# A change to a kernel

A Trainium2 kernel in raw Bass. Each change is traced through the code before it is run; then its result is given, and at the end why.

## The inputs

From the reference program:

~~~python
kernel_name = 'mk_seq_postln_d1_jaxref_r8_f10af3'
~~~

The reference program's inputs, by name, type and shape:

~~~text
L0_attn_x: float32 [4, 512, 128]
L0_attn_W_qkv: float32 [384, 128]
L0_attn_W_out: float32 [128, 128]
L0_ffn_gate_w: float32 [64, 128]
L0_ffn_gate_bias: float32 [64]
L0_ffn_Wg: float32 [64, 88, 128]
L0_ffn_Wu: float32 [64, 88, 128]
L0_ffn_Wd: float32 [64, 128, 88]
L0_ffn_Sg: float32 [176, 128]
L0_ffn_Su: float32 [176, 128]
L0_ffn_Sd: float32 [128, 176]
~~~

## The kernel

This version passes the check below. Parts that the changes do not touch are left out, as marked.

~~~python
from contextlib import ExitStack
import concourse.bass as bass
from concourse import mybir
TOK, E = 2048, 128
BATCH, SEQ = 4, 512
HEADS, HD = 16, 8
P = 128
NT = TOK // P
TPB = SEQ // P
NE, INTER = 64, 88
SHARED = 2 * INTER
GROUPS, TOPK, TOPG = 8, 8, 4
GE = NE // GROUPS
RSCALE = 2.5
SC = -(-SHARED // P)
RPC = P // NE
RC = INTER // RPC
NCH = SC + RC
SLOTS = 4
ROUNDS = RC // SLOTS
QB = TOK // 512
HA = HD + 1
HP = HA * HD
THIRDS = ((0, 6), (6, 5), (11, 5))
CW = 3 * P
NONE = -3.0e38
C_CAUSAL = 0
C_BMASK = C_CAUSAL + P
C_IDENT = C_BMASK + HEADS * HA
C_END = C_IDENT + P
def build(nc, x_tok, x_t, w_qkv, w_out, gate_w, gate_bias, w_chunks, consts, out):
    f32 = mybir.dt.float32
    f32r = mybir.dt.float32r
    ALU = mybir.AluOpType
    ACT = mybir.ActivationFunctionType
    AX = mybir.AxisListType
    ds = bass.ds
    ctx = ExitStack()
    with ctx:
        def sb(name, shape, dt=f32):
            return ctx.enter_context(nc.sbuf_tensor(name, shape, dt))
        def sem(name):
            return ctx.enter_context(nc.semaphore(name))
# ... lines 44 to 52 left out
        ident = cst[:, C_IDENT:C_IDENT + P]
# ... lines 54 to 81 left out
        sc = sb("sc", [P, TPB, NE])
# ... lines 83 to 90 left out
        gtop = sb("gtop", [P, TPB, GROUPS])
        gtake = sb("gtake", [P, TPB, GROUPS])
        gleft = sb("gleft", [P, TPB, GROUPS])
        gm = sb("gm", [P, TPB * GROUPS])
        sg4 = sb("sg4", [P, TPB * GROUPS, GE])
        top = sb("top", [P, TPB, TOPK])
        left = sb("left", [P, TPB, NE])
        wt = sb("wt", [P, TPB, NE])
        wsum = sb("wsum", [P, 3, TPB])
        rwd = sb("rwd", [P, TPB, NE, RPC])
        rt = sb("rt", [P, TOK])
        raw = sb("raw", [P, SLOTS, CW])
        wh = sb("wh", [P, SLOTS, CW], f32r)
        wl = sb("wl", [P, SLOTS, CW], f32r)
        ug = sb("ug", [P, 4, 512])
        hh = sb("hh", [P, 4, 512])
        hhi = sb("hhi", [P, 4, 512], f32r)
        hlo = sb("hlo", [P, 4, 512], f32r)
        osb = sb("osb", [P, QB, 512])
        bns2 = sb("bns2", [P, NT, 6])
        mv2 = sb("mv2", [P, NT, 2])
        vare2 = sb("vare2", [P, NT])
        std2 = sb("std2", [P, NT])
        rstd2 = sb("rstd2", [P, NT])
        shift2 = sb("shift2", [P, NT])
        yo = xtok
        bank = [ctx.enter_context(nc.psum_tensor(f"bank{i}", [P, 512], f32)) for i in range(8)]
# ... lines 118 to 120 left out
        bbk = bank[7]
# ... lines 122 to 135 left out
        s_vev = sem("s_vev")
# ... lines 137 to 165 left out
        s_lg = sem("s_lg")
        s_sig = sem("s_sig")
        s_sfc = sem("s_sfc")
        s_grp = sem("s_grp")
        s_rch = sem("s_rch")
        s_settled = sem("s_settled")
        s_rw = sem("s_rw")
        s_rtt = sem("s_rtt")
        s_idr = sem("s_idr")
        s_rte = sem("s_rte")
# ... lines 176 to 188 left out
        s_bn2 = sem("s_bn2")
        s_mv2 = sem("s_mv2")
        s_va2 = sem("s_va2")
        s_sd2 = sem("s_sd2")
        s_rs2 = sem("s_rs2")
        s_sh2 = sem("s_sh2")
        s_yo = sem("s_yo")
        s_out = sem("s_out")
        FIRST, SECOND, INNER, LAST = range(4)
        block = ctx.enter_context(nc.Block())
        @block.sync
        def _(sp):
            def load_x(t, b, c):
                sp.dma_start(xt[:, c, :], x_t[:, ds(t * P, P)]).then_inc(s_xt[c], 16)
            for c in range(3):
                load_x(c, 0, c)
            sp.dma_start(cst[:, :], consts).then_inc(s_cst, 16)
            load_x(3, 0, 3)
            sp.dma_start(wo[:, :], w_out).then_inc(s_small, 16)
            sp.dma_start(gw[:, :], gate_w).then_inc(s_small, 16)
            sp.dma_start(bias[:, :], gate_bias).then_inc(s_small, 16)
            sp.dma_start(xtok[:, :, :], x_tok).then_inc(s_xtok, 16)
            for ci in range(SLOTS):
                sp.dma_start(raw[:, ci, :], w_chunks[ci]).then_inc(s_raw[ci], 16)
            with sp.Fori(1, BATCH) as b:
                for c in range(4):
                    sp.wait_ge(s_proj, 4 * b + c - 3)
                    load_x(4 * b + c, b, c)
            def load_chunk(ci, k):
                sp.wait_ge(s_wh, ci - SLOTS + 1)
                sp.wait_ge(s_wl, ci - SLOTS + 1)
                sp.dma_start(raw[:, k, :], w_chunks[ds(ci, 1)].rearrange("a p n -> p (a n)"))\
                  .then_inc(s_raw[k], 16)
            with sp.Fori(1, NCH // SLOTS) as i:
                for k in range(SLOTS):
                    load_chunk(SLOTS * i + k, k)
            for k in range(NCH % SLOTS):
                load_chunk(NCH - NCH % SLOTS + k, k)
            for n in range(QB):
                sp.wait_ge(s_yo, 4 * (n + 1))
                sp.dma_start(out[:, 4 * n:4 * n + 4, :], yo[:, 4 * n:4 * n + 4, :]).then_inc(s_out, 16)
            sp.wait_ge(s_out, 16 * QB)
        @block.gpsimd
        def _(pool):
# ... lines 233 to 235 left out
            def outer(t, c, k):
                pool.wait_ge(s_fea, t + 1)
                pool.wait_ge(s_vev, t + 1)
                nc.gpsimd.tensor_tensor(
                    pr[:, k], fea[:, c, E:2 * E].rearrange("p (h d) -> p h d", h=HEADS).unsqueeze(2)
                    .to_broadcast([P, HEADS, HA, HD]),
                    vaug[:, c].unsqueeze(3).to_broadcast([P, HEADS, HA, HD]), ALU.mult).then_inc(s_pr, 1)
            def pairs(t, k):
                pool.wait_ge(s_qs, 3 * t + 3)
                v = qs[:, k].rearrange("p h a d -> p (h a) d")
                nc.gpsimd.tensor_tensor(hs[:, k], v[:, :, 0:HD // 2], v[:, :, HD // 2:HD], ALU.add)\
                    .then_inc(s_hs, 1)
            def finish(b):
                pool.wait_ge(s_x1te, b + 1)
                pool.wait_ge(s_x1h, b + 1)
                nc.gpsimd.tensor_tensor(x1tl[:, ds(512 * b, 512)], x1ts[:, :],
                                        x1th[:, ds(512 * b, 512)].bitcast(f32), ALU.subtract)\
                    .then_inc(s_x1l, 1)
            def biased(b):
                pool.wait_ge(s_sig, b + 1)
                nc.gpsimd.tensor_tensor(sfc[:, :, :].rearrange("p (t g) e -> p t (g e)", t=TPB), sc[:, :, :],
                                        bias[:, :].unsqueeze(1).to_broadcast([P, TPB, NE]), ALU.add)\
                    .then_inc(s_sfc, 1)
            def slot(b, c, kind):
                t = 4 * b + c
                if not (kind == LAST and c >= 2):
                    outer(t + 2, (c + 2) % 4, c % 2)
                if not (kind == LAST and c == 3):
                    pairs(t + 1, (c + 1) % 2)
                if c == 2 and kind != FIRST:
                    finish(b - 1)
                    biased(b - 1)
            outer(0, 0, 0)
            outer(1, 1, 1)
            pairs(0, 0)
            pool.wait_ge(s_small, 48)
            for c in range(4):
                slot(0, c, FIRST)
            slot(1, 0, SECOND)
            with pool.Fori(1, BATCH - 1) as b:
                for c in (1, 2, 3):
                    slot(b, c, INNER)
                slot(b + 1, 0, INNER)
            for c in (1, 2, 3):
                slot(BATCH - 1, c, LAST)
            def split_weights(ci, k):
                pool.wait_ge(s_wh, ci + 1)
                nc.gpsimd.tensor_tensor(wl[:, k, :], raw[:, k, :], wh[:, k, :].bitcast(f32),
                                        ALU.subtract).then_inc(s_wl, 1)
            def chunk(ci, j, last=False):
                for n in range(QB):
                    if n == 1 and not last:
                        split_weights(ci + 1, (j + 1) % SLOTS)
                    pool.wait_ge(s_hhi, 4 * ci + n + 1)
                    nc.gpsimd.tensor_tensor(hlo[:, n, :], hh[:, n, :], hhi[:, n, :].bitcast(f32),
                                            ALU.subtract).then_inc(s_hlo, 1)
# ... lines 292 to 302 left out
        def _(act):
            act.dma_start(wqkv[:, :], w_qkv).then_inc(s_wqkv, 16)
            act.wait_ge(s_ones, 4)
            def exps(t, c, queried=None):
                act.wait_ge(s_proj, t + 1)
                if queried is not None:
                    act.wait_ge(s_qt, queried)
                nc.scalar.activation(ex[:, c, :], pj[:, 0:2 * E], ACT.Exp).then_inc(s_ex, 1)
                nc.scalar.activation(re[:, c, :], pj[:, 0:2 * E], ACT.Relu).then_inc(s_re, 1)
                nc.scalar.activation(vaug[:, c, :, 0:HD],
                                     pj[:, 2 * E:3 * E].rearrange("p (h d) -> p h d", h=HEADS), ACT.Copy)\
                    .then_inc(s_vev, 1)
            def query(t, k):
                act.wait_ge(s_qt, t + 1)
                nc.scalar.activation(qt[:, k, :], qtb, ACT.Copy).then_inc(s_qte, 1)
            def out_transpose(t, k):
                act.wait_ge(s_aot, t + 1)
                nc.scalar.activation(aot[:, k, :], tbk[:, 0:P], ACT.Copy).then_inc(s_aote, 1)
            def deviation(b):
                act.wait_ge(s_vare, b + 1)
                nc.scalar.activation(std[:, :], vare[:, :], ACT.Sqrt).then_inc(s_std, 1)
            def normalise(b):
                act.wait_ge(s_shift, b + 1)
                for c in range(4):
                    nc.scalar.activation(x1s[:, c, :], xa[:, c, :], ACT.Identity, bias=shift[:, c:c + 1],
                                         scale=rstd[:, c:c + 1]).then_inc(s_x1, 1)
            def x1_transpose(b, src):
                act.wait_ge(s_x1t, b + 1)
                act.wait_ge(s_x1l, b + 1)
                nc.scalar.activation(x1ts[:, :], src[:, :], ACT.Copy).then_inc(s_x1te, 1)
                nc.scalar.activation(x1th[:, ds(512 * b, 512)], src[:, :], ACT.Copy).then_inc(s_x1h, 1)
            def scores(b, src):
                act.wait_ge(s_lg, b + 1)
                nc.scalar.activation(sc[:, :, :], src[:, 0:4 * NE].rearrange("p (c e) -> p c e", c=4), ACT.Sigmoid)\
                    .then_inc(s_sig, 1)
            def weights(b, src):
                act.wait_ge(s_rtt, b + 2)
                nc.scalar.activation(rt[:, ds(512 * b, 512)], src[:, :], ACT.Copy).then_inc(s_rte, 1)
            def slot(b, c, kind):
                t = 4 * b + c
                if not (kind == LAST and c >= 2):
                    exps(t + 2, (c + 2) % 4, t + 2)
                if not (kind == LAST and c == 3):
                    query(t + 1, (c + 1) % 2)
                if not (kind == FIRST and c == 0):
                    out_transpose(t - 1, (c + 1) % 2)
                if c == 1 and kind != FIRST:
                    normalise(b - 1)
                if c == 2 and kind != FIRST:
                    scores(b - 1, bbk)
                if c == 0 and kind != FIRST:
                    deviation(b - 1)
                    if kind != SECOND:
                        weights(b - 2, bbk)
                if c == 1 and kind != FIRST:
                    x1_transpose(b - 1, bbk)
            exps(0, 0)
            exps(1, 1)
            query(0, 0)
            act.wait_ge(s_cst, 16)
            nc.scalar.activation(identr[:, :], ident, ACT.Copy).then_inc(s_idr, 1)
            for c in range(4):
                slot(0, c, FIRST)
            slot(1, 0, SECOND)
            with act.Fori(1, BATCH - 1) as b:
                for c in (1, 2, 3):
                    slot(b, c, INNER)
                slot(b + 1, 0, INNER)
            for c in (1, 2, 3):
                slot(BATCH - 1, c, LAST)
            act.wait_ge(s_raw[0], 16)
            nc.scalar.activation(wh[:, 0, :], raw[:, 0, :], ACT.Copy).then_inc(s_wh, 1)
            out_transpose(NT - 1, 1)
            deviation(BATCH - 1)
            normalise(BATCH - 1)
            def split_weights(ci, k, loaded):
                act.wait_ge(s_raw[k], loaded)
                nc.scalar.activation(wh[:, k, :], raw[:, k, :], ACT.Copy).then_inc(s_wh, 1)
            def upper(u, n):
                act.wait_ge(s_h, u + 1)
                nc.scalar.activation(hhi[:, n, :], hh[:, n, :], ACT.Copy).then_inc(s_hhi, 1)
            def chunk(ci, j, i, first=False, last=False):
                for n in range(QB):
                    u = 4 * ci + n
                    act.wait_ge(s_g, u + 1)
                    nc.scalar.activation(gbk[n % 2][:, :], gbk[n % 2][:, :], ACT.Silu).then_inc(s_silu, 1)
                    if n == 0 and not last:
                        split_weights(ci + 1, (j + 1) % SLOTS, 16 * (i + (j + 1) // SLOTS + 1))
                    if not (first and n == 0):
                        upper(u - 1, (n + 3) % 4)
            x1_transpose(BATCH - 1, tbk)
            scores(BATCH - 1, tbk)
            weights(BATCH - 2, bbk)
            for ci in range(SC):
                chunk(ci, ci, 0, first=ci == 0)
            weights(BATCH - 1, ubk[0])
            with act.Fori(0, ROUNDS - 1) as i:
                for j in range(SC, SC + SLOTS):
                    chunk(SLOTS * i + j, j, i)
            for j in range(SC, SC + SLOTS):
                chunk(SLOTS * (ROUNDS - 1) + j, j, ROUNDS - 1, last=j == SC + SLOTS - 1)
            upper(4 * NCH - 1, 3)
            def sums_out(n):
                act.wait_ge(s_d, 4 * NCH - 3 + n)
                nc.scalar.activation(osb[:, n, :], ou[n][:, :], ACT.Copy).then_inc(s_osb[n], 1)
            sums_out(0)
            for n in range(QB):
                if n + 1 < QB:
                    sums_out(n + 1)
                act.wait_ge(s_va2, n + 1)
                nc.scalar.activation(std2[:, 4 * n:4 * n + 4], vare2[:, 4 * n:4 * n + 4], ACT.Sqrt)\
                    .then_inc(s_sd2, 1)
                act.wait_ge(s_sh2, n + 1)
                for t in range(4 * n, 4 * n + 4):
                    c = t % 4
                    nc.scalar.activation(yo[:, t, :], tails[n][:, P * c:P * c + P], ACT.Identity,
                                         bias=shift2[:, t:t + 1], scale=rstd2[:, t:t + 1]).then_inc(s_yo, 1)
        @block.vector
        def _(dve):
            V = nc.vector
            def elu(t, c):
                dve.wait_ge(s_re, t + 1)
                V.scalar_tensor_tensor(fea[:, c, :], ex[:, c, :], 1.0, re[:, c, :], ALU.min, ALU.add)\
                    .then_inc(s_fea, 1)
            def times_q(t, c, k, j):
                h0, m = THIRDS[j]
                dve.wait_ge(s_cum, 3 * t + j + 1)
                V.tensor_tensor(qs[:, k, h0:h0 + m],
                                cum[j][:, 0:HP * m].rearrange("p (h a d) -> p h a d", h=m, a=HA),
                                fea[:, c, HD * h0:HD * (h0 + m)].rearrange("p (h d) -> p h d", h=m)
                                .unsqueeze(2).to_broadcast([P, m, HA, HD]), ALU.mult).then_inc(s_qs, 1)
            def state(b, c):
                dve.wait_ge(s_st, 3 * b + c + 1)
                V.tensor_tensor(sm[:, c, :], sbk[:, 0:HEADS * HA], bmask, ALU.mult).then_inc(s_sm, 1)
            def total(t, k):
                dve.wait_ge(s_hs, t + 1)
                V.tensor_reduce(num[:, k].rearrange("p h a -> p (h a)"), hs[:, k], AX.X, ALU.add)\
                    .then_inc(s_num, 1)
            def with_state(t, b, c, k):
                dve.wait_ge(s_num, t + 1)
                if c:
                    dve.wait_ge(s_o, 3 * b + c)
                    V.tensor_tensor(nsum[:, k], ob[:, 0:HEADS * HA].rearrange("p (h a) -> p h a", h=HEADS),
                                    num[:, k], ALU.add).then_inc(s_nsum, 1)
            def denominator(b, c, k):
                if c:
                    dve.wait_ge(s_nsum, 3 * b + c)
                o = nsum[:, k] if c else num[:, k]
                V.tensor_scalar(den[:, k, :].unsqueeze(2), o[:, :, HD:HA], 1e-6, None, ALU.max).then_inc(s_den, 1)
            def reciprocal(t, k):
                dve.wait_ge(s_den, t + 1)
                V.reciprocal(rden[:, k, :], den[:, k, :]).then_inc(s_rden, 1)
            def divide(t, c, k):
                dve.wait_ge(s_rden, t + 1)
                o = nsum[:, k] if c else num[:, k]
                V.tensor_tensor(ao[:, k, :].rearrange("p (h d) -> p h d", h=HEADS), o[:, :, 0:HD],
                                rden[:, k, :].unsqueeze(2).to_broadcast([P, HEADS, HD]), ALU.mult)\
                    .then_inc(s_ao, 1)
            def residual(t, c):
                dve.wait_ge(s_y, t + 1)
                V.tensor_tensor(xa[:, c, :], tbk[:, P:2 * P], xtok[:, ds(t, 1), :].rearrange("p a e -> p (a e)"),
                                ALU.add).then_inc(s_xa, 1)
            def statistics(t, c):
                dve.wait_ge(s_xa, t + 1)
                V.bn_stats(bns[:, c, :], xa[:, c, :]).then_inc(s_bn, 1)
            def variance(b):
                half = E // 2
                dve.wait_ge(s_bn, 4 * b + 4)
                V.tensor_tensor(st[:, :, 0:1], bns[:, :, 1:2], bns[:, :, 4:5], ALU.add).then_inc(s_mv, 1)
                V.tensor_tensor(st[:, :, 1:2], bns[:, :, 1:2], bns[:, :, 4:5], ALU.subtract).then_inc(s_mv, 1)
                V.tensor_tensor(st[:, :, 2:3], bns[:, :, 2:3], bns[:, :, 5:6], ALU.add).then_inc(s_mv, 1)
                dve.wait_ge(s_mv, 6 * b + 3)
                V.tensor_scalar(mean[:, :].unsqueeze(2), st[:, :, 0:1], 0.5, None, ALU.mult).then_inc(s_mv, 1)
                V.tensor_tensor(st[:, :, 3:4], st[:, :, 1:2], st[:, :, 1:2], ALU.mult).then_inc(s_mv, 1)
                V.tensor_scalar(st[:, :, 4:5], st[:, :, 2:3], 0.5 / half, 1e-5, ALU.mult, ALU.add).then_inc(s_mv, 1)
                dve.wait_ge(s_mv, 6 * b + 6)
                V.scalar_tensor_tensor(vare[:, :].unsqueeze(2), st[:, :, 3:4], 0.25, st[:, :, 4:5],
                                       ALU.mult, ALU.add).then_inc(s_vare, 1)
            def scale(b):
                dve.wait_ge(s_std, b + 1)
                V.reciprocal(rstd[:, :], std[:, :]).then_inc(s_rstd, 1)
            def shifts(b):
                dve.wait_ge(s_rstd, b + 1)
                V.scalar_tensor_tensor(shift[:, :], mean[:, :], -1.0, rstd[:, :], ALU.mult, ALU.mult)\
                    .then_inc(s_shift, 1)
            STEPS = 13
            def add(ins):
                ins.then_inc(s_rch, 1)
            def settled(signal, value):
                dve.wait_ge(signal, value)
                dve.sem_inc(s_settled, 1)
            GSTEPS = 11
            def pairwise(out_, a, b_, op):
                V.tensor_tensor(out_, a, b_, op).then_inc(s_grp, 1)
            def group_1(b):
                dve.wait_ge(s_sfc, b + 1)
                pairwise(ta[:, :, :], sfc[:, :, 0:4], sfc[:, :, 4:8], ALU.max)
                pairwise(tb[:, :, :], sfc[:, :, 0:4], sfc[:, :, 4:8], ALU.min)
            def group_2(b):
                dve.wait_ge(s_grp, GSTEPS * b + 2)
                pairwise(tc[:, :, :], ta[:, :, 0:2], ta[:, :, 2:4], ALU.max)
                pairwise(td[:, :, :], ta[:, :, 0:2], ta[:, :, 2:4], ALU.min)
                pairwise(te[:, :, :], tb[:, :, 0:2], tb[:, :, 2:4], ALU.max)
            def group_3(b):
                dve.wait_ge(s_grp, GSTEPS * b + 5)
                pairwise(te[:, :, :], te[:, :, :], td[:, :, :], ALU.max)
                pairwise(ta[:, :, 0:1], tc[:, :, 0:1], tc[:, :, 1:2], ALU.max)
                pairwise(tb[:, :, 0:1], tc[:, :, 0:1], tc[:, :, 1:2], ALU.min)
            def group_4(b):
                dve.wait_ge(s_grp, GSTEPS * b + 8)
                pairwise(tf[:, :, :], te[:, :, 0:1], te[:, :, 1:2], ALU.max)
            def group_5(b):
                dve.wait_ge(s_grp, GSTEPS * b + 9)
                pairwise(tb[:, :, 0:1], tb[:, :, 0:1], tf[:, :, :], ALU.max)
            def group_6(b):
                dve.wait_ge(s_grp, GSTEPS * b + 10)
                pairwise(gs[:, :, :].rearrange("p t g -> p (t g)").unsqueeze(2), ta[:, :, 0:1], tb[:, :, 0:1], ALU.add)
            def route_1(b):
                settled(s_grp, GSTEPS * b + GSTEPS)
                for c in range(TPB):
                    last = V.max(gtop[:, c, :], gs[:, c, :])
                add(last)
            def route_2(b):
                dve.wait_ge(s_rch, STEPS * b + 1)
                add(V.tensor_copy(gtake[:, :, 0:TOPG], gtop[:, :, 0:TOPG]))
            def route_3(b):
                settled(s_rch, STEPS * b + 2)
                for c in range(TPB):
                    last = V.match_replace(gleft[:, c, :], gtake[:, c, :], gs[:, c, :], NONE)
                add(last)
            def route_4(b):
                dve.wait_ge(s_rch, STEPS * b + 3)
                add(V.tensor_scalar(gm[:, :], gleft[:, :, :].rearrange("p t g -> p (t g)"), NONE, None, ALU.is_equal))
            def route_5(b):
                dve.wait_ge(s_rch, STEPS * b + 4)
                add(V.tensor_tensor(sg4[:, :, :], sfc[:, :, :],
                                    gm[:, :].unsqueeze(2).to_broadcast([P, TPB * GROUPS, GE]), ALU.mult))
            def route_6(b):
                dve.wait_ge(s_rch, STEPS * b + 5)
                add(V.tensor_scalar(sg4[:, :, :], sg4[:, :, :], 0.0, None, ALU.add))
            sview = sg4[:, :, :].rearrange("p (t g) e -> p t (g e)", t=TPB)
            def route_7(b):
                settled(s_rch, STEPS * b + 6)
                for c in range(TPB):
                    last = V.max(top[:, c, :], sview[:, c, :])
                add(last)
            def route_8(b):
                settled(s_rch, STEPS * b + 7)
                for c in range(TPB):
                    last = V.match_replace(left[:, c, :], top[:, c, :], sview[:, c, :], NONE)
                add(last)
            def route_9(b):
                dve.wait_ge(s_rch, STEPS * b + 8)
                add(V.scalar_tensor_tensor(wt[:, :, :], left[:, :, :], NONE, sc[:, :, :], ALU.is_equal, ALU.mult))
            def route_10(b):
                dve.wait_ge(s_rch, STEPS * b + 9)
                add(V.tensor_reduce(wsum[:, 0, :], wt[:, :, :], AX.X, ALU.add))
            def route_11(b):
                dve.wait_ge(s_rch, STEPS * b + 10)
                add(V.tensor_scalar(wsum[:, 1, :], wsum[:, 0, :], 1e-20, None, ALU.add))
            def route_12(b):
                dve.wait_ge(s_rch, STEPS * b + 11)
                add(V.reciprocal(wsum[:, 2, :], wsum[:, 1, :]))
            def route_13(b):
                dve.wait_ge(s_rch, STEPS * b + 12)
                add(V.scalar_tensor_tensor(wt[:, :, :], wt[:, :, :], RSCALE,
                                           wsum[:, 2, :].unsqueeze(2).to_broadcast([P, TPB, NE]),
                                           ALU.mult, ALU.mult))
            def route_14(b):
                dve.wait_ge(s_rch, STEPS * b + 13)
                dve.wait_ge(s_rtt, b + 1)
                V.tensor_copy(rwd[:, :, :, :], wt[:, :, :].unsqueeze(3).to_broadcast([P, TPB, NE, RPC]))\
                    .then_inc(s_rw, 1)
            def slot(b, c, kind):
                t = 4 * b + c
                k, c1, k1 = c % 2, (c + 1) % 4, (c + 1) % 2
                norm = kind != FIRST
                groups = c == 3 and norm
                experts = c == 0 and kind == INNER
                running = not (kind == LAST and c == 3)
                if not (kind == LAST and c >= 2):
                    elu(t + 2, (c + 2) % 4)
                if groups:
                    group_1(b - 1)
                total(t, k)
                if groups:
                    group_2(b - 1)
                if c < 3:
                    state(b, c)
                if c == 1 and norm:
                    scale(b - 1)
                if experts:
                    route_6(b - 2)
                with_state(t, b, c, k)
                if groups:
                    group_3(b - 1)
                if c == 1 and norm:
                    shifts(b - 1)
                if running:
                    times_q(t + 1, c1, k1, 0)
                if experts:
                    route_7(b - 2)
                denominator(b, c, k)
                if groups:
                    group_4(b - 1)
                if running:
                    times_q(t + 1, c1, k1, 1)
                if experts:
                    route_8(b - 2)
                if groups:
                    group_5(b - 1)
                reciprocal(t, k)
                if running:
                    times_q(t + 1, c1, k1, 2)
                if experts:
                    route_9(b - 2)
                if groups:
                    group_6(b - 1)
                divide(t, c, k)
                if experts:
                    route_10(b - 2)
                if not (kind == FIRST and c == 0):
                    if c == 1 and norm:
                        dve.wait_ge(s_x1, 4 * b)
                    if groups:
                        route_1(b - 1)
                    residual(t - 1, (c + 3) % 4)
                    if groups:
                        route_2(b - 1)
                    if experts:
                        route_11(b - 2)
                    statistics(t - 1, (c + 3) % 4)
                if experts:
                    route_12(b - 2)
                if groups:
                    route_3(b - 1)
                if c == 0 and norm:
                    variance(b - 1)
                if groups:
                    route_4(b - 1)
                    route_5(b - 1)
                if experts:
                    route_13(b - 2)
                    route_14(b - 2)
            V.memset(gtake[:, :, TOPG:GROUPS], -NONE)
            elu(0, 0)
            elu(1, 1)
            for j in range(3):
                times_q(0, 0, 0, j)
            dve.wait_ge(s_cst, 16)
            dve.wait_ge(s_xtok, 16)
            for c in range(4):
                slot(0, c, FIRST)
            slot(1, 0, SECOND)
            with dve.Fori(1, BATCH - 1) as b:
                for c in (1, 2, 3):
                    slot(b, c, INNER)
                slot(b + 1, 0, INNER)
            for c in (1, 2, 3):
                slot(BATCH - 1, c, LAST)
            residual(NT - 1, 3)
            statistics(NT - 1, 3)
            route_6(BATCH - 2)
            variance(BATCH - 1)
            route_7(BATCH - 2)
            route_8(BATCH - 2)
            scale(BATCH - 1)
            route_9(BATCH - 2)
            shifts(BATCH - 1)
            route_10(BATCH - 2)
            route_11(BATCH - 2)
            route_12(BATCH - 2)
            route_13(BATCH - 2)
            route_14(BATCH - 2)
            def shared_unit(u):
                n = u % 4
                dve.wait_ge(s_u, u + 1)
                V.tensor_copy(ug[:, n, :], ubk[n % 2][:, :]).then_inc(s_ur, 1)
                dve.wait_ge(s_ur, u + 1)
                dve.wait_ge(s_silu, u + 1)
                V.tensor_tensor(hh[:, n, :], gbk[n % 2][:, :], ug[:, n, :], ALU.mult).then_inc(s_h, 1)
            last = BATCH - 1
            shared_unit(0)
            group_1(last)
            group_2(last)
            shared_unit(1)
            group_3(last)
            group_4(last)
            group_5(last)
            group_6(last)
            shared_unit(2)
            route_1(last)
            route_2(last)
            route_3(last)
            route_4(last)
            shared_unit(3)
# ... lines 699 to 712 left out
            def chunk(ci):
                for n in range(QB):
                    u = 4 * ci + n
                    dve.wait_ge(s_u, u + 1)
                    V.tensor_tensor(ug[:, n, :], ubk[n % 2][:, :], rt[:, 512 * n:512 * n + 512], ALU.mult)\
                        .then_inc(s_ur, 1)
                    dve.wait_ge(s_ur, u + 1)
                    dve.wait_ge(s_silu, u + 1)
                    V.tensor_tensor(hh[:, n, :], gbk[n % 2][:, :], ug[:, n, :], ALU.mult).then_inc(s_h, 1)
            dve.wait_ge(s_rte, BATCH)
            with dve.Fori(0, ROUNDS) as i:
                for j in range(SC, SC + SLOTS):
                    chunk(SLOTS * i + j)
            for n in range(QB):
# ... lines 727 to 734 left out
                dve.wait_ge(s_mv2, 4 * n + 4)
                V.tensor_scalar(vare2[:, q].unsqueeze(2), mv2[:, q, 1:2], 1e-5, None, ALU.add).then_inc(s_va2, 1)
                dve.wait_ge(s_sd2, n + 1)
                V.reciprocal(rstd2[:, q], std2[:, q]).then_inc(s_rs2, 1)
# ... lines 739 to 742 left out
        def _(pe):
            mm = nc.tensor.matmul
            def project(t, c, nth, first, t_query=None):
                pe.wait_ge(s_xt[c], 16 * nth)
                if not first:
                    pe.wait_ge(s_vev, t)
                if t_query is not None:
                    pe.wait_ge(s_qte, t_query)
                mm(pj[:, 0:3 * E], xt[:, c, :], wqkv[:, :], start=True, stop=True).then_inc(s_proj, 1)
            def query(t, c):
                pe.wait_ge(s_fea, t + 1)
                nc.tensor.transpose(qtb, fea[:, c, 0:E], ident).then_inc(s_qt, 1)
            def running(t, k, first):
                pe.wait_ge(s_pr, t + 1)
                for j, (h0, m) in enumerate(THIRDS):
                    if not first:
                        pe.wait_ge(s_qs, 3 * t + j - 2)
                    mm(cum[j][:, 0:HP * m], causal, pr[:, k, h0:h0 + m].rearrange("p h a d -> p (h a d)"),
                       start=True, stop=True).then_inc(s_cum, 1)
            def sums(b, c, first):
                t = 4 * b + c
                if c:
                    pe.wait_ge(s_qte, t + 1)
                    pe.wait_ge(s_sm, 3 * b + c)
                    if not (first and c == 1):
                        pe.wait_ge(s_nsum, 3 * b + c - 1)
                    mm(ob[:, 0:HEADS * HA], qt[:, c % 2, :], sm[:, c - 1, :], start=True, stop=True)\
                        .then_inc(s_o, 1)
                if c < 3:
                    if c == 0 and not first:
                        pe.wait_ge(s_sm, 3 * b)
                    elif c == 0:
                        pe.wait_ge(s_vev, t + 1)
                        pe.wait_ge(s_fea, t + 1)
                    mm(sbk[:, 0:HEADS * HA], fea[:, c, E:2 * E],
                       vaug[:, c].rearrange("p h a -> p (h a)"), start=(c == 0), stop=True,
                       skip_group_check=True).then_inc(s_st, 1)
            def out_transpose(t, k, first=False):
                pe.wait_ge(s_ao, t + 1)
                if not first:
                    pe.wait_ge(s_xa, t)
                nc.tensor.transpose(tbk[:, 0:P], ao[:, k, :], ident).then_inc(s_aot, 1)
            def output(t, k):
                pe.wait_ge(s_aote, t + 1)
                mm(tbk[:, P:2 * P], aot[:, k, :], wo[:, :], start=True, stop=True).then_inc(s_y, 1)
            def x1_transpose(b, dst):
                pe.wait_ge(s_x1, 4 * b + 4)
                for c in range(4):
                    last = nc.tensor.transpose(dst[:, P * c:P * c + P], x1s[:, c, :], ident)
                last.then_inc(s_x1t, 1)
            def logits(b, dst):
                pe.wait_ge(s_x1te, b + 1)
                pe.wait_ge(s_x1h, b + 1)
                for c in range(4):
                    last = mm(dst[:, NE * c:NE * c + NE], x1ts[:, P * c:P * c + P], gw[:, :], start=True, stop=True)
                last.then_inc(s_lg, 1)
            def weights(b, dst):
                pe.wait_ge(s_rw, b + 1)
                for c in range(4):
                    last = nc.tensor.transpose(dst[:, P * c:P * c + P],
                                               rwd[:, c].rearrange("p e r -> p (e r)"), ident)
                last.then_inc(s_rtt, 1)
            def slot(b, c, kind):
                t = 4 * b + c
                if not (kind == LAST and c >= 2):
                    project(t + 2, (c + 2) % 4, b + 1 + (c >= 2), False, t + 1)
                if not (kind == LAST and c == 3):
                    if kind == LAST and c == 2:
                        pe.wait_ge(s_vev, NT)
                        pe.wait_ge(s_qte, t + 1)
                    query(t + 1, (c + 1) % 4)
                if not (kind == FIRST and c == 0):
                    out_transpose(t - 1, (c + 1) % 2, kind == FIRST and c == 1)
                sums(b, c, kind == FIRST)
                if c == 2 and kind != FIRST:
                    logits(b - 1, bbk)
                if not (kind == LAST and c == 3):
                    running(t + 1, (c + 1) % 2, False)
                if not (kind == FIRST and c == 0):
                    output(t - 1, (c + 1) % 2)
                if c == 1 and kind != FIRST:
                    x1_transpose(b - 1, bbk)
                if c == 0 and kind == INNER:
                    weights(b - 2, bbk)
            pe.sem_inc(s_rtt, 1)
            pe.wait_ge(s_wqkv, 16)
            project(0, 0, 1, True)
            project(1, 1, 1, False)
            pe.wait_ge(s_cst, 16)
            pe.wait_ge(s_vev, 2)
            query(0, 0)
            running(0, 0, True)
            pe.wait_ge(s_small, 48)
            for c in range(4):
                slot(0, c, FIRST)
            slot(1, 0, SECOND)
            with pe.Fori(1, BATCH - 1) as b:
                for c in (1, 2, 3):
                    slot(b, c, INNER)
                slot(b + 1, 0, INNER)
            for c in (1, 2, 3):
                slot(BATCH - 1, c, LAST)
            def product(dst, k, col, hi, lo, start, stop):
                mm(dst, wh[:, k, col:col + P], hi, start=start, stop=False, skip_group_check=True)
                mm(dst, wh[:, k, col:col + P], lo, start=False, stop=False, skip_group_check=True)
                return mm(dst, wl[:, k, col:col + P], hi, start=False, stop=stop, skip_group_check=True)
            def down(u, k, n):
                pe.wait_ge(s_hlo, u + 1)
                product(ou[n][:, :], k, 2 * P, hhi[:, n, :], hlo[:, n, :], False, True).then_inc(s_d, 1)
            LAG = 3
            def gate_up(u, k, n):
                xs = slice(512 * n, 512 * n + 512)
                product(gbk[n % 2][:, :], k, 0, x1th[:, xs], x1tl[:, xs], True, True).then_inc(s_g, 1)
                product(ubk[n % 2][:, :], k, P, x1th[:, xs], x1tl[:, xs], True, True).then_inc(s_u, 1)
            def residual(n):
                xs = slice(512 * n, 512 * n + 512)
                if n == 0:
                    pe.wait_ge(s_idr, 1)
                    pe.wait_ge(s_vev, NT)
                elif n == 1:
                    pe.wait_ge(s_sm, 3 * BATCH)
                elif n == 2:
                    pe.wait_ge(s_nsum, 3 * BATCH)
                else:
                    pe.wait_ge(s_sig, BATCH)
                mm(ou[n][:, :], identr[:, :], x1th[:, xs], start=True, stop=False, skip_group_check=True)
                mm(ou[n][:, :], identr[:, :], x1tl[:, xs], start=False, stop=False, skip_group_check=True)
            def chunk(ci, j, n0=0):
                pe.wait_ge(s_wh, ci + 1)
                pe.wait_ge(s_wl, ci + 1)
                for n in range(n0, QB):
                    u = 4 * ci + n
                    if j == 0 and n == 3:
                        residual(3)
                    pe.wait_ge(s_h, u - 1)
                    gate_up(u, j % SLOTS, n)
                    if 4 * j + n >= LAG:
                        down(u - LAG, (4 * j + n - LAG) // 4 % SLOTS, (n - LAG) % 4)
            pe.wait_ge(s_qs, 3 * NT)
            pe.wait_ge(s_qte, NT)
            pe.wait_ge(s_wl, 1)
            gate_up(0, 0, 0)
            out_transpose(NT - 1, 1)
            residual(0)
            output(NT - 1, 1)
            residual(1)
            residual(2)
            x1_transpose(BATCH - 1, tbk)
            logits(BATCH - 1, tbk)
            weights(BATCH - 2, bbk)
            pe.wait_ge(s_rte, BATCH - 1)
            gate_up(1, 0, 1)
            pe.wait_ge(s_x1l, BATCH + 1)
            chunk(0, 0, 2)
            chunk(1, 1)
            pe.wait_ge(s_ur, 4 * SC - 1)
            weights(BATCH - 1, ubk[0])
            pe.wait_ge(s_rte, BATCH)
            with pe.Fori(0, ROUNDS) as i:
                for j in range(SC, SC + SLOTS):
                    chunk(SLOTS * i + j, j)
            def tail(n, hidden):
                pe.wait_ge(s_osb[n], 1)
                pe.wait_ge(s_h, hidden)
                for c in range(4):
                    last = nc.tensor.transpose(tails[n][:, P * c:P * c + P], osb[:, n, P * c:P * c + P], ident)
                last.then_inc(s_ot, 1)
# ... lines 910 to 921 left out
    def rows_to_columns(w, first, count, at):
        full = np.zeros((count * P, E), np.float32)
        full[:w.shape[0]] = w
        chunks[first:first + count, :, at:at + P] = full.reshape(count, P, E).transpose(0, 2, 1)
# ... lines 926 to 937 left out
    scale = float(HD) ** -0.5
# ... lines 939 to 951 left out
def kernel(**inputs):
    import concourse.bacc as _bacc
    from concourse.bass_utils import run_bass_kernel_spmd as _run
    nc = _bacc.Bacc("TRN2", target_bir_lowering=False, num_devices=1)
    arrays, args = {}, []
    for name, a in layouts(**inputs).items():
        arrays[f"in_{name}"] = a
        args.append(nc.dram_tensor(f"in_{name}", a.shape, mybir.dt.from_np(a.dtype), kind="ExternalInput").ap())
    o = nc.dram_tensor("out_x", (BATCH, SEQ, E), mybir.dt.float32, kind="ExternalOutput").ap()
    build(nc, *args, o.rearrange("b (j p) e -> p (b j) e", p=P))
    r = _run(nc, [arrays], core_ids=[0])
    return r.results[0]["out_x"]
~~~

## The check

Each version is built for the chip and then run in the instruction-level simulator with its race detector on. The run must end, and the outputs must be finite and agree with the reference within bounds. A version can fail by a data race, a semaphore race, a deadlock, NaN or inf, wrong values, a read of memory that it has not written, or a refusal by the build. The simulator fills memory that was never written with NaN and refuses most reads of bytes that still belong to an earlier tile.

## Change 1, to the kernel above

~~~diff
--- before.py
+++ after.py
@@ -97,7 +97,7 @@
         left = sb("left", [P, TPB, NE])
         wt = sb("wt", [P, TPB, NE])
         wsum = sb("wsum", [P, 3, TPB])
-        rwd = sb("rwd", [P, TPB, NE, RPC])
+        rwd = sb("rwd", [P, NT, NE, RPC])
         rt = sb("rt", [P, TOK])
         raw = sb("raw", [P, SLOTS, CW])
         wh = sb("wh", [P, SLOTS, CW], f32r)
@@ -195,6 +195,7 @@
         s_yo = sem("s_yo")
         s_out = sem("s_out")
         FIRST, SECOND, INNER, LAST = range(4)
+        STEPS = 13
         block = ctx.enter_context(nc.Block())
         @block.sync
         def _(sp):
@@ -260,11 +261,12 @@
                 t = 4 * b + c
                 if not (kind == LAST and c >= 2):
                     outer(t + 2, (c + 2) % 4, c % 2)
+                if c == 3 and kind != FIRST:
+                    biased(b - 1)
                 if not (kind == LAST and c == 3):
                     pairs(t + 1, (c + 1) % 2)
                 if c == 2 and kind != FIRST:
                     finish(b - 1)
-                    biased(b - 1)
             outer(0, 0, 0)
             outer(1, 1, 1)
             pairs(0, 0)
@@ -336,12 +338,12 @@
                 nc.scalar.activation(sc[:, :, :], src[:, 0:4 * NE].rearrange("p (c e) -> p c e", c=4), ACT.Sigmoid)\
                     .then_inc(s_sig, 1)
             def weights(b, src):
-                act.wait_ge(s_rtt, b + 2)
+                act.wait_ge(s_rtt, b + 1)
                 nc.scalar.activation(rt[:, ds(512 * b, 512)], src[:, :], ACT.Copy).then_inc(s_rte, 1)
             def slot(b, c, kind):
                 t = 4 * b + c
-                if not (kind == LAST and c >= 2):
-                    exps(t + 2, (c + 2) % 4, t + 2)
+                if not (kind == LAST):
+                    exps(t + 3, (c + 3) % 4, t + 2)
                 if not (kind == LAST and c == 3):
                     query(t + 1, (c + 1) % 2)
                 if not (kind == FIRST and c == 0):
@@ -349,15 +351,14 @@
                 if c == 1 and kind != FIRST:
                     normalise(b - 1)
                 if c == 2 and kind != FIRST:
+                    x1_transpose(b - 1, bbk)
+                if c == 3 and kind != FIRST:
                     scores(b - 1, bbk)
                 if c == 0 and kind != FIRST:
                     deviation(b - 1)
-                    if kind != SECOND:
-                        weights(b - 2, bbk)
-                if c == 1 and kind != FIRST:
-                    x1_transpose(b - 1, bbk)
             exps(0, 0)
             exps(1, 1)
+            exps(2, 2)
             query(0, 0)
             act.wait_ge(s_cst, 16)
             nc.scalar.activation(identr[:, :], ident, ACT.Copy).then_inc(s_idr, 1)
@@ -372,7 +373,9 @@
                 slot(BATCH - 1, c, LAST)
             act.wait_ge(s_raw[0], 16)
             nc.scalar.activation(wh[:, 0, :], raw[:, 0, :], ACT.Copy).then_inc(s_wh, 1)
+            weights(0, bbk)
             out_transpose(NT - 1, 1)
+            weights(1, bbk)
             deviation(BATCH - 1)
             normalise(BATCH - 1)
             def split_weights(ci, k, loaded):
@@ -391,6 +394,7 @@
                     if not (first and n == 0):
                         upper(u - 1, (n + 3) % 4)
             x1_transpose(BATCH - 1, tbk)
+            act.wait_ge(s_rch, STEPS * (BATCH - 2) + 9)
             scores(BATCH - 1, tbk)
             weights(BATCH - 2, bbk)
             for ci in range(SC):
@@ -485,7 +489,6 @@
                 dve.wait_ge(s_rstd, b + 1)
                 V.scalar_tensor_tensor(shift[:, :], mean[:, :], -1.0, rstd[:, :], ALU.mult, ALU.mult)\
                     .then_inc(s_shift, 1)
-            STEPS = 13
             def add(ins):
                 ins.then_inc(s_rch, 1)
             def settled(signal, value):
@@ -570,8 +573,7 @@
                                            ALU.mult, ALU.mult))
             def route_14(b):
                 dve.wait_ge(s_rch, STEPS * b + 13)
-                dve.wait_ge(s_rtt, b + 1)
-                V.tensor_copy(rwd[:, :, :, :], wt[:, :, :].unsqueeze(3).to_broadcast([P, TPB, NE, RPC]))\
+                V.tensor_copy(rwd[:, ds(TPB * b, TPB), :, :], wt[:, :, :].unsqueeze(3).to_broadcast([P, TPB, NE, RPC]))\
                     .then_inc(s_rw, 1)
             def slot(b, c, kind):
                 t = 4 * b + c
@@ -582,68 +584,63 @@
                 running = not (kind == LAST and c == 3)
                 if not (kind == LAST and c >= 2):
                     elu(t + 2, (c + 2) % 4)
-                if groups:
-                    group_1(b - 1)
                 total(t, k)
-                if groups:
-                    group_2(b - 1)
                 if c < 3:
                     state(b, c)
                 if c == 1 and norm:
                     scale(b - 1)
                 if experts:
-                    route_6(b - 2)
+                    route_3(b - 2)
                 with_state(t, b, c, k)
-                if groups:
-                    group_3(b - 1)
                 if c == 1 and norm:
                     shifts(b - 1)
+                if experts:
+                    route_4(b - 2)
                 if running:
                     times_q(t + 1, c1, k1, 0)
                 if experts:
-                    route_7(b - 2)
+                    route_5(b - 2)
                 denominator(b, c, k)
-                if groups:
-                    group_4(b - 1)
                 if running:
                     times_q(t + 1, c1, k1, 1)
                 if experts:
-                    route_8(b - 2)
+                    route_6(b - 2)
                 if groups:
-                    group_5(b - 1)
+                    group_1(b - 1)
                 reciprocal(t, k)
                 if running:
                     times_q(t + 1, c1, k1, 2)
                 if experts:
-                    route_9(b - 2)
+                    route_7(b - 2)
                 if groups:
-                    group_6(b - 1)
+                    group_2(b - 1)
                 divide(t, c, k)
                 if experts:
-                    route_10(b - 2)
+                    route_8(b - 2)
+                if groups:
+                    group_3(b - 1)
                 if not (kind == FIRST and c == 0):
                     if c == 1 and norm:
                         dve.wait_ge(s_x1, 4 * b)
+                    residual(t - 1, (c + 3) % 4)
+                    if experts:
+                        route_9(b - 2)
                     if groups:
-                        route_1(b - 1)
-                    residual(t - 1, (c + 3) % 4)
-                    if groups:
-                        route_2(b - 1)
-                    if experts:
-                        route_11(b - 2)
+                        group_4(b - 1)
+                        group_5(b - 1)
                     statistics(t - 1, (c + 3) % 4)
-                if experts:
-                    route_12(b - 2)
-                if groups:
-                    route_3(b - 1)
                 if c == 0 and norm:
                     variance(b - 1)
-                if groups:
-                    route_4(b - 1)
-                    route_5(b - 1)
                 if experts:
+                    route_10(b - 2)
+                    route_11(b - 2)
+                    route_12(b - 2)
                     route_13(b - 2)
                     route_14(b - 2)
+                if groups:
+                    group_6(b - 1)
+                    route_1(b - 1)
+                    route_2(b - 1)
             V.memset(gtake[:, :, TOPG:GROUPS], -NONE)
             elu(0, 0)
             elu(1, 1)
@@ -660,20 +657,24 @@
                 slot(b + 1, 0, INNER)
             for c in (1, 2, 3):
                 slot(BATCH - 1, c, LAST)
+            before, last = BATCH - 2, BATCH - 1
             residual(NT - 1, 3)
+            route_3(before)
             statistics(NT - 1, 3)
-            route_6(BATCH - 2)
-            variance(BATCH - 1)
-            route_7(BATCH - 2)
-            route_8(BATCH - 2)
-            scale(BATCH - 1)
-            route_9(BATCH - 2)
-            shifts(BATCH - 1)
-            route_10(BATCH - 2)
-            route_11(BATCH - 2)
-            route_12(BATCH - 2)
-            route_13(BATCH - 2)
-            route_14(BATCH - 2)
+            route_4(before)
+            variance(last)
+            route_5(before)
+            route_6(before)
+            route_7(before)
+            scale(last)
+            route_8(before)
+            shifts(last)
+            route_9(before)
+            route_10(before)
+            route_11(before)
+            route_12(before)
+            route_13(before)
+            route_14(before)
             def shared_unit(u):
                 n = u % 4
                 dve.wait_ge(s_u, u + 1)
@@ -681,7 +682,6 @@
                 dve.wait_ge(s_ur, u + 1)
                 dve.wait_ge(s_silu, u + 1)
                 V.tensor_tensor(hh[:, n, :], gbk[n % 2][:, :], ug[:, n, :], ALU.mult).then_inc(s_h, 1)
-            last = BATCH - 1
             shared_unit(0)
             group_1(last)
             group_2(last)
@@ -800,36 +800,34 @@
                 pe.wait_ge(s_rw, b + 1)
                 for c in range(4):
                     last = nc.tensor.transpose(dst[:, P * c:P * c + P],
-                                               rwd[:, c].rearrange("p e r -> p (e r)"), ident)
+                                               rwd[:, TPB * b + c].rearrange("p e r -> p (e r)"), ident)
                 last.then_inc(s_rtt, 1)
             def slot(b, c, kind):
                 t = 4 * b + c
-                if not (kind == LAST and c >= 2):
-                    project(t + 2, (c + 2) % 4, b + 1 + (c >= 2), False, t + 1)
+                if kind != LAST:
+                    project(t + 3, (c + 3) % 4, b + 1 + (c >= 1), False, t + 1)
                 if not (kind == LAST and c == 3):
-                    if kind == LAST and c == 2:
+                    if kind == LAST:
                         pe.wait_ge(s_vev, NT)
                         pe.wait_ge(s_qte, t + 1)
                     query(t + 1, (c + 1) % 4)
                 if not (kind == FIRST and c == 0):
                     out_transpose(t - 1, (c + 1) % 2, kind == FIRST and c == 1)
+                if c == 2 and kind != FIRST:
+                    x1_transpose(b - 1, bbk)
                 sums(b, c, kind == FIRST)
+                if not (kind == LAST and c == 3):
+                    running(t + 1, (c + 1) % 2, False)
                 if c == 2 and kind != FIRST:
                     logits(b - 1, bbk)
-                if not (kind == LAST and c == 3):
-                    running(t + 1, (c + 1) % 2, False)
                 if not (kind == FIRST and c == 0):
                     output(t - 1, (c + 1) % 2)
-                if c == 1 and kind != FIRST:
-                    x1_transpose(b - 1, bbk)
-                if c == 0 and kind == INNER:
-                    weights(b - 2, bbk)
-            pe.sem_inc(s_rtt, 1)
             pe.wait_ge(s_wqkv, 16)
             project(0, 0, 1, True)
             project(1, 1, 1, False)
+            project(2, 2, 1, False)
             pe.wait_ge(s_cst, 16)
-            pe.wait_ge(s_vev, 2)
+            pe.wait_ge(s_vev, 3)
             query(0, 0)
             running(0, 0, True)
             pe.wait_ge(s_small, 48)
@@ -882,13 +880,18 @@
             pe.wait_ge(s_qte, NT)
             pe.wait_ge(s_wl, 1)
             gate_up(0, 0, 0)
+            pe.wait_ge(s_sig, BATCH - 1)
+            weights(0, bbk)
             out_transpose(NT - 1, 1)
             residual(0)
             output(NT - 1, 1)
             residual(1)
             residual(2)
+            pe.wait_ge(s_rte, 1)
+            weights(1, bbk)
             x1_transpose(BATCH - 1, tbk)
             logits(BATCH - 1, tbk)
+            pe.wait_ge(s_rte, 2)
             weights(BATCH - 2, bbk)
             pe.wait_ge(s_rte, BATCH - 1)
             gate_up(1, 0, 1)
~~~

### Trace

1. The hunks, in order.
- `rwd` grows from TPB to NT tiles.
- `STEPS` moves to the scope of `build`.
- Pool `biased` moves from c==2 to c==3, ahead of `pairs`.
- ACT `weights` waits b+1 on `s_rtt`. `exps` runs three tiles ahead (`pj`, `ex`, `re`, `vaug`). `x1_transpose` moves to c==2 and `scores` to c==3. `weights(0)`, `weights(1)` move to the tail, and a wait on `s_rch` is added.
- DVE: groups and routes are re-spread over c==3, the next c==0 and the tail. `route_14` loses its `s_rtt` wait and writes `rwd` at `ds(TPB * b, TPB)`.
- PE: `project` runs three ahead, `x1_transpose` moves to c==2, the preset of `s_rtt` is removed, and the tail takes the `weights` calls with waits on `s_sig` and `s_rte`.

2. `rwd` goes from 2048 to 8192 bytes per partition, 6 KiB more. Some declarations are left out, so no total can be formed; the printed big buffers are far below the roughly 208 KiB that the Trainium skill gives as usable. `route_14` takes b = 0, 1 in the loop, then 2 and 3, touching tiles 0-3, 4-7, 8-11, 12-15. PE reads `rwd[:, TPB * b + c]` after `s_rw` reaches b+1. Each batch has its own bytes, so the dropped wait protects nothing now.

3. `s_rtt` count. The preset is gone; the four PE `weights` raise it to 1..4, and ACT waits b+1, which is 1..4. The only other printed waiter, in `route_14`, was removed. Consistent.

4. Prologue. PE projects 0, 1, 2, each waiting `s_vev` t, then waits `s_vev` 3 before `query(0)`. ACT does `exps` 0, 1, 2 with no query wait, then `query(0)`. `elu(0)` needs `s_re` 1. Slot 0: `project(3)` waits `s_vev` 3 and `s_qte` 1, so `pj` has been read; `exps(3,3,2)` waits `s_proj` 4 and `s_qt` 2. It ends cleanly.

5. Is `xt` loaded in time? `project(4,0,2)` in slot 1 waits `s_xt[0]` 32; that load waits `s_proj` 1. `project(3,3,1)` waits 16. The last is `project(15,3,4)` in slot (3,0), run as INNER, waiting 64. ACT matches with `exps(15)`. The LAST slots do neither on both engines. PE queries 14 and 15 then wait `s_vev` 16 and `s_qte` 14, 15, which replaces the waits lost with `project`.

6. Does `exps(t+3)` overwrite tile t-1 too early? It waits `s_qt` t+2, the completion of `query(t+1)`. That waits `s_fea` t+2, so `elu(t-1)` has read `ex` and `re`. PE runs `sums(t-1)` in slot t-1 before `query(t+1)`, and the Trainium skill says matmuls complete in program order. `running(t)`, also before it, waits `s_pr` t+1, so `outer(t-1)` has read `vaug`. The four-slot rotation holds.

7. Does `pr` keep its protection? `outer(t+2)` overwrites `pr` of tile t. Its `s_vev` t+3 now follows only `query(t)`, which precedes `running(t)`, so that path no longer proves anything. The other wait, `s_fea` t+3, is raised by `elu(t+2)` in DVE slot t, after `times_q(t, 2)`, which waited `s_cum` 3t+3. So `running(t)` has finished, through `pool.wait_ge(s_fea, t + 1)`. Similarly `elu(t+2)` overwrites `fea` of t-2 after `s_re` t+3, hence `s_qt` t+1, hence after `sums(t-2)` and `outer(t-1)`.

8. Bank 7 in the loop. PE `x1_transpose(b-1)` at c==2 waits `s_x1` 4b from the ACT normalise at c==1; ACT copies; `logits` wait `s_x1te` and `s_x1h`; `scores` read at c==3. The next transpose needs the next batch's `s_x1`, via `s_shift`; DVE passed `group_1` by then, which needed `s_sfc`, hence `s_sig`. So `scores` has finished reading. The wait on `s_x1l` b for `x1_transpose(b-1)` implies one preset, as PE's final `BATCH + 1` also does; its line is left out and untouched.

9. Cycles at c==3? `group_1` waits `biased`, which waits `scores`, which waits PE `logits` of slot 2. ACT before `scores` needs only `project(t+3)`, `query(t+1)` and `out_transpose(t-1)`; the last needs `divide(t-1)` of the preceding DVE slot. `biased` precedes `pairs(t+1)`, whose `s_qs` 3t+6 comes after `group_1` in DVE order; the reverse order would hang, but the move avoids that. At c==2 Pool runs `pairs` before `finish`, so DVE is not held.

10. Route order. Slots (1,3), (2,3), (3,3) do groups and routes 1-2 for batches 0, 1, 2; (2,0), (3,0) do routes 3-14 for 0, 1; the tail does them for 2. `s_rch` advances 1..13, 14..26, 27..39, and each wait names the preceding step. `group_4` then `group_5` waits 9; `group_6` waits 10; `route_1` waits 11. `gs` and `gtake` are read by `route_3` before the next batch's `group_6` and `route_2`.

11. `sc` and `sfc`. In slot (2,0) routes 5 and 9 of batch 0 read them; `scores(1)` and `biased(1)` at (2,3) follow the shifts at (2,1), with later `s_rch` waits on DVE proving completion. In the tail `route_9(2)` follows `shifts(3)`, so this chain would not protect `sc`; the new ACT wait is 13*2+9 = 35, exactly `route_9(2)`. `STEPS` is visible there. It covers `sfc` as well, since `biased(3)` must wait on that `s_sig`.

12. Tail handshake. PE: `gate_up(0)`, `s_sig` 3, `weights(0)`, transpose, residuals, `s_rte` 1, `weights(1)`, `x1_transpose(3)`, `logits(3)`, `s_rte` 2, `weights(2)`, `s_rte` 3, then `gate_up(1)`. ACT: `wh`, `weights(0)`, `out_transpose(15)`, `weights(1)`, deviation, normalise, transpose, wait 35, `scores(3)`, `weights(2)`. `s_rw` 1 and 2 come from slots (2,0), (3,0). DVE reaches 35 needing only `s_std` from ACT, which precedes that wait. Every transpose into `bbk` follows the preceding `s_rte` or `s_sig`, so reads and writes of the bank do not overlap. No cycle.

13. DVE lines 699 to 712 are left out and unchanged; the last batch's remaining routes presumably stand there, and `last` is still bound earlier. Nothing printed conflicts. No fault was found. The riskiest access is Pool's overwrite of `pr`, closed by the wait on `s_fea`; next is `scores(3)` over `sc`, closed by `act.wait_ge(s_rch, STEPS * (BATCH - 2) + 9)`. The forecast is a pass.

Verdict before the run: it passes the check (chance of passing: 90 in 100).

### Result

The version passed the check.

## Why change 1 passed

A near version failed with a data race:

~~~text
RaceCondition: Single-core race (core 0)
WRITE(sc) without proper synchronization with prior op READ(sc) which is DVE instruction #327, but this WRITE is only synchronized with DVE instructions through #326.
Prior Instruction I-1551 : DVE TensorScalarPtr wait:S[s_rch]>=34 out=[dt.float32@wt_set:[[256, 128], [1, 256]]] in=[dt.float32@left_set:[[256, 128], [1, 256]], -300000000000000000000000000000000000000, dt.float32@sc_set:[[256, 128], [1, 256]]] op0=AluOpType.is_equal reverse0=False op1=AluOpType.mult reverse1=False apply_transpose=False is_tensor_scalar_addr=False is_scalar_tensor_tensor=True is_tensor_tensor_scan=False negate_second_output=False  update:S[s_rch]++1
[cut]
~~~

From that version to this one:

~~~diff
--- before.py
+++ after.py
@@ -196,4 +196,5 @@
         s_out = sem("s_out")
         FIRST, SECOND, INNER, LAST = range(4)
+        STEPS = 13
         block = ctx.enter_context(nc.Block())
         @block.sync
@@ -394,4 +395,5 @@
                         upper(u - 1, (n + 3) % 4)
             x1_transpose(BATCH - 1, tbk)
+            act.wait_ge(s_rch, STEPS * (BATCH - 2) + 9)
             scores(BATCH - 1, tbk)
             weights(BATCH - 2, bbk)
@@ -488,5 +490,4 @@
                 V.scalar_tensor_tensor(shift[:, :], mean[:, :], -1.0, rstd[:, :], ALU.mult, ALU.mult)\
                     .then_inc(s_shift, 1)
-            STEPS = 13
             def add(ins):
                 ins.then_inc(s_rch, 1)
~~~

The place most easily broken is `scores(BATCH - 1, tbk)`, which overwrites `sc`. Routes now run later: in the tail, `route_9(before)` reads `sc` for batch 2 after `shifts(last)`. The chain from `shifts` through `s_shift`, `normalise`, `s_x1`, the PE transposes and logits to `s_lg` therefore proves only DVE work before `shifts`, not `route_9`.

The added `act.wait_ge(s_rch, STEPS * (BATCH - 2) + 9)` waits for 13 * 2 + 9 = 35. `route_9(2)` itself waits for 34 and makes the count 35 on completion, so the read of `sc` has ended.

The near version lacks that wait. Its message names the pair: a WRITE of `sc` against DVE #327, I-1551, which waits `S[s_rch]>=34` and reads `sc_set` into `wt_set`; the write was ordered only through #326. That is `route_9(2)`. `STEPS` moves up only so that the ACT code can name it.

The kernel before the change had the opposite order: `shifts(BATCH - 1)` came after `route_9(BATCH - 2)` in the DVE queue, so the chain from `s_shift` already covered that read of `sc` and no extra wait was needed.

The deciding rule, that a write must be ordered after a prior read's completion, comes from the message.

The trace in hindsight. The forecast was right. Step 11 decided it: it named `sc`, saw that `route_9(2)` follows `shifts(3)`, and computed 35.

Step 7 holds on recount: `exps(t+2)` runs in ACT slot t-1 with `queried` t+1, so `s_vev` t+3 follows only `query(t)`, and the wait on `s_fea` t+3 closes the gap. Step 12 is incomplete where it says that DVE reaches 35 needing only `s_std` from ACT: `residual(NT - 1, 3)` also waits `s_y`, which rests on ACT's `out_transpose(NT - 1, 1)`, but that too precedes the added wait, so there is still no cycle.

Step 8 rests on a left-out preset of `s_x1l`, and step 13 guesses at the left-out DVE lines. The pass settles the doubts about the simulator's check, not the chip.

To carry over. When reads of a shared buffer are moved later on one engine, check whether the semaphore chain guarding the next write still starts at or after the last read; here a wait on that read's own count closed the gap.
